# Segmented attention block with compressive memory, normalisation and small gating networks

A Trainium2 kernel in raw Bass, and a series of changes to it. Each change is traced through the code, then its result is given.

The kernel walks four pairs of batch rows, four segments per pair, as one step per segment: the first three pairs in a hardware loop and the last pair unrolled. In each step the tensor engine projects the next segment, computes masked scores, reads values and the memory `M`, and transposes rows, while the scalar engine evacuates banks and takes exponentials, the vector engine does maxima, divisions, statistics and updates of `M`, and the pool engine does the feature map, gating and residual. Two PSUM banks, `t_bank[0]` and `t_bank[1]`, are shared by a fixed list of jobs, and `t_job` turns a job name into a bank and a running number. Every engine that uses these banks must meet its jobs in that list's order, with `t_full` counting fills and `t_free` counting releases. Every other hand-over goes through a counting semaphore with increments attached to the producing instruction, apart from a few starting counts given by `sem_inc`.

## The inputs

The reference program's inputs, by name, type and shape:

~~~text
L0_attn_x: float32 [8, 512, 256]
L0_attn_Wq: float32 [256, 1024]
L0_attn_Wk: float32 [256, 1024]
L0_attn_Wv: float32 [256, 1024]
L0_attn_Wo: float32 [1024, 256]
L0_attn_betas: float32 [1, 16, 1, 64]
L0_attn_memory0: float32 [1, 16, 64, 64]
L0_attn_z0: float32 [1, 16, 1, 64]
L0_ffn_cn_w1: float32 [256, 256]
L0_ffn_cn_b1: float32 [256]
L0_ffn_cn_w2: float32 [256, 128]
L0_ffn_cn_b2: float32 [128]
L0_ffn_cn_w3: float32 [128, 64]
L0_ffn_cn_b3: float32 [64]
L0_ffn_cn_w4: float32 [64, 1]
L0_ffn_cn_b4: float32 [1]
L0_ffn_gc_w1: float32 [256, 128]
L0_ffn_gc_b1: float32 [128]
L0_ffn_gc_w2: float32 [128, 64]
L0_ffn_gc_b2: float32 [64]
L0_ffn_gc_w3: float32 [64, 1]
L0_ffn_gc_b3: float32 [1]
L0_ffn_adaptive_range: float32 [1]
~~~

## The kernel

This version passes the check below. Parts that the changes do not touch are left out, as marked.

~~~python
from contextlib import ExitStack
import concourse.bass as bass
from concourse import mybir
ALU = mybir.AluOpType
ACT = mybir.ActivationFunctionType
AX = mybir.AxisListType
F32 = mybir.dt.float32
F16 = mybir.dt.float16
BF16 = mybir.dt.bfloat16
P = 128
B, S, D = 8, 512, 256
H, DK, LSEG = 16, 64, 128
NSEG = S // LSEG
C = H * DK // DK
PAIRS = B // 2
NT = PAIRS * NSEG
TILE = 2 * D
UNITS = 2 * H
GROUPS = 4
GU = UNITS // GROUPS
GP = GU // 2
DV1 = DK + 1
VS = DK + 4
EPS = 1e-5
SCALE = DK ** -0.5
MASKED = -1e30
KT = D // P
CYCLES = 3
BASE, GMIX, TMIX = 0.1, 0.7, 0.3
NB = 512
STEP_JOBS = ["Q1", "K1", "A0", "A1", "A2", "A3", "Y", "Q2", "K2", "N", "U0a", "U0b", "U1a", "U1b",
             "Q3", "K3", "F", "U2a", "U2b", "Q0", "K0", "U3a", "U3b"]
BODY_JOBS = [(s, j) for s in range(NSEG) for j in STEP_JOBS if s < NSEG - 1 or j[0] != "U"]
LAST_JOBS = ([(s, j) for s, j in BODY_JOBS if not (s >= NSEG - 2 and j == "N")
              and not (s == NSEG - 1 and j in ("Q0", "K0"))]
             + [(NSEG, j) for j in ("A0", "A1", "A2", "A3", "Y", "F")])
PRO_JOBS = 4
assert len(BODY_JOBS) % 2 == 0 and BODY_JOBS[-2:] == [(NSEG - 1, "Q0"), (NSEG - 1, "K0")]
def t_job(bp, s, name):
    if s == -1:
        bp, s = bp - 1, NSEG - 1
    jobs = LAST_JOBS if isinstance(bp, int) and bp == PAIRS - 1 else BODY_JOBS
    n = jobs.index((s, name))
    return n % 2, PRO_JOBS // 2 + len(BODY_JOBS) // 2 * bp + n // 2
def infini_block_kernel(nc, x, Wq, Wk, Wv, Wo, betas, memory0, z0, cw1, cb1, cw2, cb2, cw3, cb3,
                        cw4, cb4, gw1, gb1, gw2, gb2, gw3, gb3, adaptive_range, out):
    ctx = ExitStack()
    with ctx:
        ctx.enter_context(nc.allow_non_contiguous_dma(reason="vectors onto partitions"))
        def sem(name):
            return ctx.enter_context(nc.semaphore(name))
        WORDS = 53200
        arena = ctx.enter_context(nc.sbuf_tensor("arena", [P, WORDS], F32))
        ps = ctx.enter_context(nc.psum_tensor("ps", [P, 8, 512], F32))
# ... lines 55 to 58 left out
        def alloc(words, dt=F32):
            off = top[0]
            top[0] += words
            assert top[0] <= WORDS, top[0]
            return at(off, words, dt)
        XT = alloc(KT * (B * S + 2 * P)).rearrange("p (k n) -> p k n", k=KT)
        xrow = [alloc(TILE) for _ in range(NSEG)]
        row = alloc(TILE)
        nrow = alloc(TILE)
        w16_off = top[0]
        W16 = [alloc(KT * 3 * 1024 // 2, F16).rearrange("p (k x n) -> p k x n", k=KT, x=6) for _ in range(2)]
        Wo_sb = alloc(8 * D).rearrange("p (j n) -> p j n", j=8)
        q0_off = top[0]
        q_pos = [alloc(UNITS * DK)]
        k_pos = [alloc(UNITS * DK)]
# ... lines 74 to 83 left out
        M = alloc(UNITS // 2 * 2 * DV1).rearrange("p (j h e) -> p j h e", j=UNITS // 2, h=2)
# ... lines 85 to 91 left out
        PT = alloc(GU * P).rearrange("p (h j i) -> p h j i", h=2, j=GP)
        Pr = alloc(GU * P).rearrange("p (h j i) -> p h j i", h=2, j=GP)
        AB = [alloc(2 * 4 * DK).rearrange("p (m u e) -> p m u e", m=2, u=4) for _ in range(2)]
# ... lines 95 to 190 left out
        x2_dram = nc.dram_tensor("x2_rows", (P, (NT + 1) * TILE), F32).ap()
# ... lines 192 to 224 left out
        def memory_stands(eng, bp, s, g):
            if s == 0:
                eng.wait_ge(m_reset, bp * 8 + 2 * (g + 1))
            else:
                for a in "ab":
                    b, n = t_job(bp, s - 1, f"U{g}{a}")
                    eng.wait_ge(t_free[b], n + 1)
        with nc.Block() as block:
            @block.sync
            def _(sp):
                for t in range(2):
                    for dst, src in blocks(xrow[t], x_rows, 0, t):
                        sp.dma_start(dst, src).then_inc(x_in[t], 16)
                for i, w in enumerate((Wq, Wk, Wv)):
                    sp.dma_start(w_raw[i], w.rearrange("(k p) n -> p k n", k=KT)).then_inc(w_in[i], 16)
                sp.dma_start(Wo_sb, Wo.rearrange("(j p) n -> p j n", p=P)).then_inc(c_in, 16)
                sp.dma_start(gate, betas.rearrange("a h b e -> (a b) (h e)").to_broadcast([P, H * DK])
                              ).then_inc(c_in, 16)
                for par in range(2):
                    sp.dma_start(M0[64 * par:64 * par + 64, :, 0:DK],
                                  memory0[0].rearrange("(j r) d e -> r d j e", r=2)[par]).then_inc(c_in, 16)
                    sp.dma_start(M0[64 * par:64 * par + 64, :, DK:DV1],
                                  z0[0].rearrange("(j r) a d -> r d j a", r=2)[par]).then_inc(c_in, 16)
                for dst, src in blocks(xrow[2], x_rows, 0, 2):
                    sp.dma_start(dst, src).then_inc(x_in[2], 16)
                def step(bp, s, load=True):
                    m = bp * NSEG + (s + 1)
                    sp.wait_ge(x2_done, m)
                    sp.dma_start(x2_dram[:, bass.ds((bp * NSEG + s) * TILE, TILE)], xrow[(s + 3) % 4]
                                 ).then_inc(x2_out, 16)
                    if load:
                        sp.wait_ge(x2_out, m * 16)
                        sp.wait_ge(x2n_done, m)
                        b, seg = (bp, 3) if s == 0 else (bp + 1, s - 1)
                        for dst, src in blocks(xrow[(s + 3) % 4], x_rows, b, seg):
                            sp.dma_start(dst, src).then_inc(x_in[(s + 3) % 4], 16)
                with sp.Fori(0, PAIRS - 1) as bp:
                    for s in range(NSEG):
                        step(bp, s)
                for s in range(NSEG):
                    step(PAIRS - 1, s, s == 0)
                sp.wait_ge(x_full, NT * 6)
                col = lambda v: v.rearrange("(p a) -> p a", a=1)
                for dst, src in (
# ... lines 269 to 273 left out
                        (ar, col(adaptive_range).to_broadcast([P, 1]))):
                    sp.dma_start(dst, src).then_inc(f_in, 16)
                sp.wait_ge(x2_done, NT + 1)
                sp.dma_start(x2_dram[:, NT * TILE:(NT + 1) * TILE], xrow[(NT - 1) % 4]).then_inc(x2_out, 16)
                sp.wait_ge(x2_out, (NT + 1) * 16)
                sp.wait_ge(pm_full, 8 * NT)
                sp.wait_ge(att_done, 8 * NT + 8)
                for bp in range(PAIRS):
                    sp.dma_start(xr[:, bp * NSEG * TILE:(bp + 1) * NSEG * TILE],
                                 x2_dram[:, (bp * NSEG + 1) * TILE:((bp + 1) * NSEG + 1) * TILE]).then_inc(xr_in, 16)
                for t in range(NT):
                    sp.wait_ge(o_done, t + 1)
                    for src, dst in blocks(xr[:, t * TILE:(t + 1) * TILE], out_rows, t // NSEG, t % NSEG):
                        sp.dma_start(dst, src).then_inc(out_st, 16)
                sp.wait_ge(out_st, 16 * 4 * NT)
            @block.gpsimd
            def _(pool):
# ... lines 291 to 300 left out
                pool.affine_select(out=maskS, in_=maskS, compare_op=ALU.is_ge, fill=MASKED, base=0,
                                   pattern=[[0, GP], [-1, P]], channel_multiplier=1).then_inc(consts, 1)
                pool.memset(M, 0.0).then_inc(init, 1)
                pool.memset(att, 0.0).then_inc(init, 1)
                pool.memset(xrow[3], 0.0).then_inc(init, 1)
                pool.memset(v_pos[0].rearrange("p (u e) -> p u e", u=UNITS)[:, :, DK:DV1], 1.0).then_inc(init, 1)
                def deviation(rs, mv, stat, done, n):
                    pool.wait_ge(stat, n * 4)
                    pool.tensor_tensor(rs, mv[:, :, 1], eps, ALU.add).then_inc(done, 1)
                    pool.wait_ge(done, n * 2 - 1)
                    pool.tensor_tensor(rs, rs, mhalf, ALU.pow).then_inc(done, 1)
                for t in range(2):
                    deviation(n_rs, n_mv, n_stat, n_rstd, t + 1)
                pool.wait_ge(g_exp, 1)
                pool.tensor_scalar(gate, gate, 1.0, None, ALU.add).then_inc(g_done, 1)
                pool.wait_ge(w_lo, 6)
                pool.memset(v_pos[1].rearrange("p (u e) -> p u e", u=UNITS)[:, :, DK:DV1], 1.0).then_inc(init, 1)
                def elu_k(bp, s, g):
                    n = 4 * s + g
                    dst = sk[:, g * GU * DK:(g + 1) * GU * DK]
                    pool.wait_ge(ek_done, bp * 16 + n + 1)
                    pool.tensor_tensor(dst, dst, k_pos[s % 2][:, g * GU * DK:(g + 1) * GU * DK],
                                       ALU.add).then_inc(sk_part, 1)
                    pool.wait_ge(sk_part, bp * 16 + n + 1)
                    pool.tensor_tensor(dst, dst, ek, ALU.add).then_inc(sk_done, 1)
# ... lines 326 to 341 left out
                def y_dev(bp, s):
                    deviation(r_rs, r_mv, y_stat, y_rstd, bp * NSEG + (s + 1))
                def residual(bp, s):
                    m = bp * NSEG + (s + 1)
                    pool.wait_ge(yn_done, m)
                    x2 = xrow[(s + 3) % 4]
                    pool.tensor_tensor(x2, x2, row, ALU.add).then_inc(x2_done, 1)
                def x2_dev(bp, s):
                    deviation(r_rs, r_mv, x2_stat, x2_rstd, bp * NSEG + (s + 1))
                def step(bp, s, ahead=True):
                    elu_k(bp, s, 0)
                    elu_k(bp, s, 1)
                    gated(bp, s, 0, 0)
                    gated(bp, s, 0, 1)
                    if ahead:
                        deviation(n_rs, n_mv, n_stat, n_rstd, bp * NSEG + (s + 3))
                    y_dev(bp, s)
                    elu_k(bp, s, 2)
                    residual(bp, s)
                    gated(bp, s, 1, 0)
                    x2_dev(bp, s)
                    gated(bp, s, 1, 1)
                    elu_k(bp, s, 3)
                    gated(bp, s, 2, 0)
                    gated(bp, s, 2, 1)
                    gated(bp, s, 3, 0)
                    gated(bp, s, 3, 1)
                pool.wait_ge(init, 5)
                pool.sem_inc(att_done, 8)
                pool.sem_inc(sk_done, 1)
# ... lines 372 to 407 left out
                        finish(bb - 1)
                    if bb < PAIRS - 1:
                        update((CYCLES - 1) * B + bb * 2, bb)
                finish(PAIRS - 1)
            @block.scalar
            def _(act):
                def weights(i):
                    act.wait_ge(w_in[i], 16)
                    for k in range(KT):
                        act.activation(W16[0][:, k, 2 * i:2 * i + 2, :].rearrange("p s (d c) -> p (s d) c", c=C),
                                       w_raw[i][:, k, :].rearrange("p (c d) -> p d c", c=C),
                                       ACT.Copy).then_inc(w_hi, 1)
                def take_n(job, par, n):
                    b, k = job
                    act.wait_ge(t_full[b], k + 1)
                    act.activation(xcur[par][:, 0, :, :].rearrange("p k r -> p (k r)"), t_bank[b],
                                   ACT.Copy).then_inc(hi_done, 1)
                take_n((0, 0), 0, 1)
                weights(0)
                take_n((1, 0), 1, 2)
                weights(1)
                weights(2)
                act.wait_ge(c_in, 96)
                act.activation(gate, gate, ACT.Exp, scale=-1.0).then_inc(g_exp, 1)
                act.wait_ge(init, 1)
                for g in range(GROUPS):
                    for par in range(2):
                        p = slice(64 * par, 64 * par + 64)
                        act.activation(M[p, GP * g:GP * g + GP, par, :],
                                       M0[p, GP * g % (H // 2):GP * g % (H // 2) + GP, :],
                                       ACT.Copy).then_inc(m_reset, 1)
                def take_q(bp, s, g):
                    b, n = t_job(bp, s, f"Q{g}")
                    G = 4 * s + g + (4 if g == 0 else 0)
                    act.wait_ge(t_full[b], n + 1)
                    act.activation(qhT[g % 2].rearrange("p j i -> p (j i)"), t_bank[b], ACT.Copy).then_inc(qk_act, 1)
                    act.activation(eq, t_bank[b], ACT.Relu, scale=-1.0).then_inc(qk_act, 1)
                    act.wait_ge(qk_act, bp * 64 + 4 * G + 2)
                    act.activation(eq, eq, ACT.Exp, scale=-1.0).then_inc(qk_act, 1)
                    b, n = t_job(bp, s, f"K{g}")
                    act.wait_ge(t_full[b], n + 1)
                    act.activation(khT[g % 2].rearrange("p j i -> p (j i)"), t_bank[b], ACT.Copy).then_inc(qk_act, 1)
                def exp_k(bp, s, g):
                    n = 4 * s + g
                    cols = slice(g * GU * DK, (g + 1) * GU * DK)
                    if g == 0:
                        act.wait_ge(x_free, bp * 24 + 6 * s + 4)
                    memory_stands(act, bp, s, g)
                    act.activation(sk[:, cols], k_pos[s % 2][:, cols], ACT.Relu, scale=-1.0).then_inc(rk_done, 1)
                    act.wait_ge(rk_done, bp * 16 + n + 1)
                    act.wait_ge(sk_done, bp * 16 + (n + 1))
                    act.activation(ek, sk[:, cols], ACT.Exp, scale=-1.0).then_inc(ek_done, 1)
                def probs(bp, s, g):
                    G = 4 * s + g
                    for par in range(2):
                        act.wait_ge(m_done, bp * 64 + (4 * G + 2 * par + 2))
                        for j in range(GP):
                            last = act.activation(Pr[:, par, j, :], s_bank[:, par, j * P:(j + 1) * P], ACT.Exp,
                                                  scale=SCALE, bias=shift[:, par, j:j + 1])
                        last.then_inc(e_done, 1)
                def take_p(bp, s, g):
                    act.wait_ge(pt_full, bp * 16 + 4 * s + g + 1)
                    act.activation(PT.rearrange("p h j i -> p (h j i)"), s_bank.rearrange("p h n -> p (h n)"),
                                   ACT.Copy).then_inc(p_done, 1)
                def take_a(job, i):
                    b, n = job
                    act.wait_ge(t_full[b], n + 1)
                    act.activation(attT[:, i // 2, 4 * (i % 2):4 * (i % 2) + 4, :].rearrange("p j r -> p (j r)"),
                                   t_bank[b], ACT.Copy).then_inc(t_free[b], 1)
                def take_y(job):
                    b, n = job
                    act.wait_ge(t_full[b], n + 1)
                    act.activation(row, t_bank[b], ACT.Copy).then_inc(t_free[b], 1)
                def take_f(job, t):
                    b, n = job
                    act.wait_ge(t_full[b], n + 1)
                    act.activation(XT[:, :, xt_cols(t)], t_bank[b].rearrange("p (k r) -> p k r", k=KT),
                                   ACT.Copy).then_inc(xt_done, 1)
                def step(bp, s, ahead=True, last=False):
                    exp_k(bp, s, 0)
                    probs(bp, s, 0)
                    take_p(bp, s, 0)
                    take_q(bp, s, 1)
                    exp_k(bp, s, 1)
                    take_a(t_job(bp, s, "A0"), 0)
                    take_a(t_job(bp, s, "A1"), 1)
                    probs(bp, s, 1)
                    take_a(t_job(bp, s, "A2"), 2)
                    take_a(t_job(bp, s, "A3"), 3)
                    take_p(bp, s, 1)
                    take_y(t_job(bp, s, "Y"))
                    take_q(bp, s, 2)
                    exp_k(bp, s, 2)
                    if ahead:
                        take_n(t_job(bp, s, "N"), s % 2, bp * NSEG + (s + 3))
                    probs(bp, s, 2)
                    take_p(bp, s, 2)
                    take_q(bp, s, 3)
                    exp_k(bp, s, 3)
                    take_f(t_job(bp, s, "F"), bp * NSEG + (s - 1))
                    probs(bp, s, 3)
                    take_p(bp, s, 3)
                    if not last:
                        take_q(bp, s, 0)
                act.sem_inc(p_done, 1)
                take_q(0, -1, 0)
                with act.Fori(0, PAIRS - 1) as bp:
                    for s in range(NSEG):
                        step(bp, s)
                for s in range(NSEG):
                    step(PAIRS - 1, s, s < NSEG - 2, s == NSEG - 1)
                def net(half, layer):
                    cols = net_in[half][0]
# ... lines 521 to 559 left out
                def layers(n, half=None, last=None):
                    layer1(n, half)
                    layer2(n)
                    layers34(n, last)
                def normalise(t):
                    act.wait_ge(f_nb_done, t + 1)
                    if t >= 4:
                        act.wait_ge(o_done, t - 3)
                    for w in range(2):
                        act.activation(fn[t % 4][:, w * D:(w + 1) * D], back_bank[t % 4][:, w * D:(w + 1) * D],
                                       ACT.Identity, scale=f_rs[t % 4][:, w:w + 1],
                                       bias=f_nb[t % 4][:, w:w + 1]).then_inc(fn_done, 1)
                act.wait_ge(f_in, 16 * 15)
                act.activation(w4r[0:64], ones[0:64], ACT.Copy, scale=w4[0:64]).then_inc(rep_done, 1)
                act.activation(g3r[0:64], ones[0:64], ACT.Copy, scale=g3[0:64]).then_inc(rep_done, 1)
                layer1(0, 0)
                for i in range(4):
# ... lines 577 to 592 left out
            def _(dve):
                def rows_stats(st, mv, src, done, n):
                    for w in range(2):
                        dve.bn_stats(st[:, w, :], src[:, w * D:(w + 1) * D]).then_inc(done, 1)
                    dve.wait_ge(done, n * 4 - 2)
                    dve.memset(spare, 0.0)
                    for w in range(2):
                        dve.bn_aggr(mv[:, w, :], st[:, w, :]).then_inc(done, 1)
                def normalise(dst, src, mv, rs):
                    for w in range(2):
                        last = dve.tensor_scalar(dst[:, w * D:(w + 1) * D], src[:, w * D:(w + 1) * D],
                                                 mv[:, w, 0:1], rs[:, w:w + 1], ALU.subtract, ALU.mult)
                    return last
                def n_stats(r, loads, n):
                    dve.wait_ge(x_in[r], loads)
                    rows_stats(n_st, n_mv, xrow[r], n_stat, n)
                def n_norm(r, n):
                    dve.wait_ge(n_rstd, n * 2)
                    normalise(nrow, xrow[r], n_mv, n_rs).then_inc(xn_done, 1)
                def split(job, par, n):
                    b, _ = job
                    dve.wait_ge(hi_done, n)
                    hi, lo = (xcur[par][:, i, :, :].rearrange("p k r -> p (k r)") for i in range(2))
                    dve.tensor_tensor(lo, t_bank[b], hi, ALU.subtract).then_inc(t_free[b], 1)
                def reset(g):
                    j0 = GP * g % (H // 2)
                    for par in range(2):
                        p = slice(64 * par, 64 * par + 64)
                        dve.tensor_copy(M[p, GP * g:GP * g + GP, par, :],
                                        M0[p, j0:j0 + GP, :]).then_inc(m_reset, 1)
                def low_weights(i):
                    for k in range(KT):
                        hi, lo = (W16[n][:, k, 2 * i:2 * i + 2, :].rearrange("p s (d c) -> p (s d) c", c=C)
                                  for n in range(2))
                        dve.wait_ge(w_hi, 2 * i + k + 1)
                        dve.tensor_tensor(lo, w_raw[i][:, k, :].rearrange("p (c d) -> p d c", c=C), hi,
                                          ALU.subtract).then_inc(w_lo, 1)
                n_stats(0, 64, 1)
                n_norm(0, 1)
                n_stats(1, 64, 2)
                split((0, 0), 0, 1)
                n_norm(1, 2)
                low_weights(0)
                split((1, 0), 1, 2)
                low_weights(1)
                def take_x(bp, s, i, first=False):
                    n = 6 if not first else 0
                    par = 0 if first else (s + 1) % 2
                    dve.wait_ge(x_full, bp * 24 + 6 * s + n + i + 1)
                    if not first and i == 2:
                        dve.wait_ge(sk_done, bp * 16 + (4 * s + 1))
                    dst = (q_pos, k_pos, v_pos)[i // 2][par].rearrange("p (u e) -> p e u", u=UNITS)
                    d0 = 32 * (i % 2)
                    bank = first_banks[i] if first else x_bank
                    dve.transpose(dst[:, d0:d0 + 32, :],
                                  bank.rearrange("p w (d c) -> p d w c", c=C)).then_inc(x_free, 1)
                def take_q(bp, s, g):
                    b, n = t_job(bp, s, f"Q{g}")
                    G = 4 * s + g + (4 if g == 0 else 0)
                    T = t_bank[b]
                    f = lambda a: a.rearrange("p j i -> p (j i)")
                    dve.wait_ge(qk_act, bp * 64 + 4 * G + 3)
                    dve.scalar_tensor_tensor(f(sqT[g % 2]), T, 1.0, eq, ALU.add, ALU.max)
                    dve.tensor_tensor(f(qlT[g % 2]), T, f(qhT[g % 2]), ALU.subtract).then_inc(t_free[b], 1)
                    b, n = t_job(bp, s, f"K{g}")
                    dve.wait_ge(qk_act, bp * 64 + 4 * G + 4)
                    dve.tensor_tensor(f(klT[g % 2]), t_bank[b], f(khT[g % 2]), ALU.subtract).then_inc(t_free[b], 1)
                def maxima(bp, s, g):
                    G = 4 * s + g
                    dve.wait_ge(s_full, bp * 16 + G + 1)
                    for par in range(2):
                        dve.tensor_reduce(negm[:, par, :], s_bank[:, par, :].rearrange("p (j i) -> p j i", j=GP),
                                          AX.X, ALU.max, negate=True).then_inc(m_done, 1)
                        dve.wait_ge(m_done, bp * 64 + (4 * G + 2 * par + 1))
                        dve.tensor_scalar(shift[:, par, :], negm[:, par, :], SCALE, None,
                                          ALU.mult).then_inc(m_done, 1)
                def divide(bp, s, g, half):
                    n = 8 * s + 2 * g + half
                    rd = pm_bank[:, :, 0:4 * DV1].rearrange("p m (u e) -> p m u e", u=4)
                    dve.wait_ge(pm_full, bp * 32 + n + 1)
                    dve.reciprocal(rr, rd[:, :, :, DK]).then_inc(rr_done, 1)
                    dve.wait_ge(rr_done, bp * 32 + n + 1)
                    dve.wait_ge(att_done, bp * 32 + n + 7)
                    dve.tensor_tensor(AB[half], rd[:, :, :, 0:DK],
                                      rr.rearrange("p m (u a) -> p m u a", a=1).to_broadcast([P, 2, 4, DK]),
                                      ALU.mult).then_inc(pm_free, 1)
                def remember(bp, s, g, last=False):
                    if s == NSEG - 1:
                        if last:
                            return
                        dve.wait_ge(pm_full, bp * 32 + 8 * s + 2 * g + 2)
                        reset(g)
                        return
                    for a in range(2):
                        b, n = t_job(bp, s, f"U{g}{'ab'[a]}")
                        T = t_bank[b][:, 0:4 * DV1].rearrange("p (j h e) -> p j h e", j=2, h=2)
                        dve.wait_ge(t_full[b], n + 1)
                        for par in range(2):
                            p = slice(64 * par, 64 * par + 64)
                            m = M[p, GP * g + 2 * a:GP * g + 2 * a + 2, par, :]
                            last = dve.tensor_tensor(m, T[p, :, par, :], m, ALU.add)
                        last.then_inc(t_free[b], 1)
                def y_norm(bp, s):
                    m = bp * NSEG + (s + 1)
                    dve.wait_ge(y_rstd, m * 2)
                    normalise(row, row, r_mv, r_rs).then_inc(yn_done, 1)
                def x2_norm(bp, s):
                    m = bp * NSEG + (s + 1)
                    dve.wait_ge(x2_rstd, m * 2)
                    normalise(row, xrow[(s + 3) % 4], r_mv, r_rs).then_inc(x2n_done, 1)
                def y_stats(bp, s):
                    m = bp * NSEG + (s + 1)
                    b, n = t_job(bp, s, "Y")
                    dve.wait_ge(t_free[b], n + 1)
                    rows_stats(r_st, r_mv, row, y_stat, m)
                def x2_stats(bp, s):
                    m = bp * NSEG + (s + 1)
                    dve.wait_ge(x2_done, m)
                    rows_stats(r_st, r_mv, xrow[(s + 3) % 4], x2_stat, m)
                def seq_sums(bp, s):
# ... lines 713 to 716 left out
                    dve.tensor_reduce(dst.rearrange("p (k y) -> p k y", k=KT),
                                      t_bank[b].rearrange("p (k r y h) -> p k y r h", k=KT, y=2, h=H),
                                      AX.XY, ALU.add).then_inc(t_free[b], 1)
                    if s != 1:
                        dve.wait_ge(t_free[b], n + 1)
                        if s == 2:
                            b, n = t_job(bp, 1, "F")
                            dve.wait_ge(t_free[b], n + 1)
                        else:
                            dve.wait_ge(gs_done, bp * 3 + (1 if s == 0 else s))
                        to = gacc if s in (2, 3) else gsum[:, bass.ds(bp * 4 if s == 0 else PAIRS * 4, 4)]
                        dve.tensor_tensor(to, gacc, gpart, ALU.add).then_inc(gs_done, 1)
# ... lines 729 to 734 left out
                def step(bp, s, ahead=True, last=False):
                    maxima(bp, s, 0)
                    if not last:
                        take_x(bp, s, 0)
                    to_rows(bp * 32 + 8 * s + 8)
                    take_q(bp, s, 1)
                    if not last:
                        take_x(bp, s, 1)
                    divide(bp, s, 0, 0)
                    maxima(bp, s, 1)
                    divide(bp, s, 0, 1)
                    if not last:
                        take_x(bp, s, 2)
                    if ahead:
                        n_stats((s + 2) % 4, bp * 64 + 64 * (1 + (s + 2) // 4), bp * NSEG + (s + 3))
                    if ahead:
                        n_norm((s + 2) % 4, bp * NSEG + (s + 3))
                    y_stats(bp, s)
                    take_q(bp, s, 2)
                    divide(bp, s, 1, 0)
                    y_norm(bp, s)
                    if not last:
                        take_x(bp, s, 3)
                    if ahead:
                        split(t_job(bp, s, "N"), s % 2, bp * NSEG + (s + 3))
                    maxima(bp, s, 2)
                    remember(bp, s, 0, last)
                    divide(bp, s, 1, 1)
                    remember(bp, s, 1, last)
                    x2_stats(bp, s)
                    x2_norm(bp, s)
                    take_q(bp, s, 3)
                    if not last:
                        take_x(bp, s, 4)
                    divide(bp, s, 2, 0)
                    seq_sums(bp, s)
                    maxima(bp, s, 3)
                    divide(bp, s, 2, 1)
                    remember(bp, s, 2, last)
                    if not last:
                        take_q(bp, s, 0)
                    divide(bp, s, 3, 0)
                    if not last:
                        take_x(bp, s, 5)
                    divide(bp, s, 3, 1)
                    remember(bp, s, 3, last)
                dve.wait_ge(init, 4)
                dve.memset(gacc, 0.0).then_inc(gs_done, 1)
                dve.sem_inc(pm_free, 1)
                def gate_part(i):
                    dve.wait_ge(g_done, 1)
                    part = gate[:, i * H * DK // 4:(i + 1) * H * DK // 4]
                    dve.reciprocal(part, part).then_inc(g_done, 1)
                take_x(0, 0, 0, first=True)
                take_x(0, 0, 1, first=True)
                low_weights(2)
                take_x(0, 0, 2, first=True)
                gate_part(0)
                take_x(0, 0, 3, first=True)
                gate_part(1)
                take_q(0, -1, 0)
                gate_part(2)
                take_x(0, 0, 4, first=True)
                take_x(0, 0, 5, first=True)
                gate_part(3)
                with dve.Fori(0, PAIRS - 1) as bp:
                    for s in range(NSEG):
                        step(bp, s)
                for s in range(NSEG):
                    step(PAIRS - 1, s, s < NSEG - 2, s == NSEG - 1)
                def couple(half):
                    cols = net_in[half][0]
# ... lines 807 to 876 left out
            def _(pe):
                pe.wait_ge(consts, 9)
                def turn_rows(job, src, ready, n):
                    b, m = job
                    pe.wait_ge(ready, n)
                    if not (isinstance(m, int) and m == 0):
                        pe.wait_ge(t_free[b], m)
                    for w in range(2):
                        for k in range(KT):
                            last = pe.transpose(
                                t_bank[b].rearrange("p (k w r) -> p k w r", k=KT, w=2)[:, k, w, :],
                                src[:, w * D + k * P:w * D + (k + 1) * P], identf)
                    last.then_inc(t_full[b], 1)
                def project(bp, s, i, first=False):
                    par = 0 if first else (s + 1) % 2
                    if first and i == 0:
                        pe.wait_ge(t_free[0], 1)
                    if first:
                        pe.wait_ge(w_lo, 2 * (i // 2 + 1))
                    if first and i >= 2:
                        pe.wait_ge(x_free, i - 1)
                    elif not first:
                        pe.wait_ge(x_free, bp * 24 + (6 * s + i + 6))
                    bank = first_banks[i] if first else x_bank
                    xc = xcur[par]
                    for w in range(2):
                        n = 0
                        for k in range(KT):
                            for lx, lw in ((0, 0), (0, 1), (1, 0)):
                                last = pe.matmul(bank[:, w, :], xc[:, lx, k, w * P:(w + 1) * P],
                                                 W16[lw][:, k, i, :], start=(n == 0), stop=(n == 5))
                                n += 1
                    last.then_inc(x_full, 1)
                def turn(bp, s, g, which="QK"):
                    par = (s + (1 if g == 0 else 0)) % 2
                    for m in which:
                        src = {"Q": q_pos, "K": k_pos}[m]
                        b, n = t_job(bp, s, f"{m}{g}")
                        pe.wait_ge(t_free[b], n)
                        if g == 0:
                            pe.wait_ge(x_free, bp * 24 + 6 * (s + 1) + (2 if m == "Q" else 4))
                        for j in range(GP):
                            u = GU * g + 2 * j
                            last = pe.transpose(t_bank[b][:, j * P:(j + 1) * P],
                                                src[par][:, u * DK:(u + 2) * DK], identf)
                        last.then_inc(t_full[b], 1)
                def scores(bp, s, g):
                    G = 4 * s + g
                    for m in "QK":
                        b, n = t_job(bp, s - 1 if g == 0 else s, f"{m}{g}")
                        pe.wait_ge(t_free[b], n + 1)
                    pe.wait_ge(p_done, bp * 16 + G + 1)
                    for par in range(2):
                        pe.matmul(s_bank[:, par, :], identb, maskS, start=True, stop=False)
                    for j in range(GP):
                        for n, (a, c) in enumerate(((qhT, khT), (qhT, klT), (qlT, khT))):
                            for par in range(2):
                                p = slice(64 * par, 64 * par + 64)
                                last = pe.matmul(s_bank[:, par, j * P:(j + 1) * P], a[g % 2][p, j, :],
                                                 c[g % 2][p, j, :], start=False,
                                                 stop=(j == GP - 1 and n == 2))
                    last.then_inc(s_full, 1)
                def turn_probs(bp, s, g):
                    G = 4 * s + g
                    for par in range(2):
                        pe.wait_ge(e_done, bp * 32 + 2 * G + par + 1)
                        for j in range(GP):
                            last = pe.transpose(s_bank[:, par, j * P:(j + 1) * P], Pr[:, par, j, :], identf)
                    last.then_inc(pt_full, 1)
                def read_out(bp, s, g, half):
                    n = 8 * s + 2 * g + half
                    v = v_pos[s % 2].rearrange("p (u e) -> p u e", u=UNITS)
                    pe.wait_ge(p_done, bp * 16 + 4 * s + g + 2)
                    if g == 0:
                        pe.wait_ge(x_free, bp * 24 + 6 * s + 6)
                    pe.wait_ge(pm_free, bp * 32 + n + 1)
                    for u in range(4):
                        j, par = 2 * half + u // 2, u % 2
                        pe.matmul(pm_bank[:, 0, u * DV1:(u + 1) * DV1], PT[:, par, j, :],
                                  v[:, GU * g + 2 * j + par, 0:DV1], start=True, stop=True)
                    memory_stands(pe, bp, s, g)
                    for a in range(2):
                        j = 2 * half + a
                        last = pe.matmul(pm_bank[:, 1, a * 2 * DV1:(a + 1) * 2 * DV1], sqT[g % 2][:, j, :],
                                         M[:, GP * g + j, :, :], start=True, stop=True)
                    last.then_inc(pm_full, 1)
                def remember(bp, s, g):
                    if s == NSEG - 1:
                        return
                    v = v_pos[s % 2].rearrange("p (u e) -> p u e", u=UNITS)
                    pe.wait_ge(sk_done, bp * 16 + (4 * s + g + 2))
                    for a in range(2):
                        b, n = t_job(bp, s, f"U{g}{'ab'[a]}")
                        pe.wait_ge(t_free[b], n)
                        for i in range(2):
                            u = GU * g + 4 * a + 2 * i
                            last = pe.matmul(t_bank[b][:, i * 2 * DV1:(i + 1) * 2 * DV1],
                                             sk[:, u * DK:(u + 2) * DK], v[:, u:u + 2, 0:DV1],
                                             start=True, stop=True)
                        last.then_inc(t_full[b], 1)
                def turn_att(job, i, n):
                    b, k = job
                    pe.wait_ge(nat_done, n)
                    pe.wait_ge(t_free[b], k)
                    for a in range(4):
                        j = 4 * (i % 2) + a
# ... lines 983 to 986 left out
                def project_out(job, turned):
                    b, k = job
                    stored = {a: n + 1 for a, n in turned if a != b}
                    for a, n in stored.items():
                        pe.wait_ge(t_free[a], n)
                    pe.wait_ge(t_free[b], k)
                    for w in range(2):
                        for j in range(8):
# ... lines 995 to 997 left out
                def step(bp, s, ahead=True, last=False):
# ... lines 999 to 1016 left out
                    project_out(t_job(bp, s, "Y"), [t_job(bp, s, a) for a in ("A2", "A3")])
                    turn(bp, s, 2, "Q")
                    read_out(bp, s, 1, 0)
                    turn(bp, s, 2, "K")
                    if not last:
                        project(bp, s, 3)
                    if ahead:
                        turn_rows(t_job(bp, s, "N"), nrow, xn_done, bp * NSEG + (s + 3))
                    scores(bp, s, 2)
                    remember(bp, s, 0)
                    read_out(bp, s, 1, 1)
                    remember(bp, s, 1)
                    turn_probs(bp, s, 2)
                    turn(bp, s, 3)
                    if not last:
                        project(bp, s, 4)
                    read_out(bp, s, 2, 0)
                    turn_rows(t_job(bp, s, "F"), row, x2n_done, bp * NSEG + (s + 1))
                    scores(bp, s, 3)
                    remember(bp, s, 2)
                    read_out(bp, s, 2, 1)
                    turn_probs(bp, s, 3)
                    if not last:
                        turn(bp, s, 0)
                    if not last:
                        project(bp, s, 5)
                    read_out(bp, s, 3, 0)
                    remember(bp, s, 3)
                    read_out(bp, s, 3, 1)
                for t in range(2):
                    turn_rows((t, 0), nrow, xn_done, t + 1)
                for i in range(4):
                    project(0, 0, i, first=True)
                turn(0, -1, 0)
                for i in range(4, 6):
                    project(0, 0, i, first=True)
                pe.wait_ge(c_in, 96)
                with pe.Fori(0, PAIRS - 1) as bp:
                    for s in range(NSEG):
                        step(bp, s)
                for s in range(NSEG):
                    step(PAIRS - 1, s, s < NSEG - 2, s == NSEG - 1)
                def net(half, layer):
                    cols, pairs = net_in[half]
                    z = net_bank[half][:, cols]
                    if layer == 0:
                        pe.wait_ge(gs_done, 3 * (PAIRS - 1) + 2 if half == 0 else 3 * PAIRS + 2)
                        b, n = net_job[half]
                        pe.wait_ge(t_free[b], n + half)
                        for k in range(KT):
                            last = pe.matmul(z, g1[:, k, :], gsum_k[:, k, pairs, :], start=(k == 0), stop=(k == 1))
# ... lines 1068 to 1150 left out
_INS = ['L0_attn_x', 'L0_attn_Wq', 'L0_attn_Wk', 'L0_attn_Wv', 'L0_attn_Wo', 'L0_attn_betas', 'L0_attn_memory0',
# ... lines 1152 to 1154 left out
_OUTS = [((8, 512, 256), 'float32')]
def kernel(**inputs):
# ... lines 1157 to 1162 left out
    for name in _INS:
        a = _np.ascontiguousarray(inputs[name])
        arrays[f"in_{name}_dram"] = a
        args.append(nc.dram_tensor(f"in_{name}_dram", a.shape, _mybir.dt.from_np(a.dtype), kind="ExternalInput").ap())
    for i, (shape, dtype) in enumerate(_OUTS):
        dt = _mybir.dt.from_np(_np.dtype(dtype))
        args.append(nc.dram_tensor(f"out_{i}_dram", shape, dt, kind="ExternalOutput").ap())
# ... lines 1170 to 1174 left out
~~~

## The check

Each version is built for the chip and then run in the instruction-level simulator with its race detector on. The run must end, and the outputs must be finite and agree with the reference within bounds. A version can fail by a data race (a PSUM bank conflict among them), a semaphore race, a deadlock, NaN or inf, wrong values, a read of memory that it has not written, or a refusal by the build. The simulator fills memory that was never written with NaN and refuses most reads of bytes that still belong to an earlier tile.

## Change 1, to the kernel above

~~~diff
--- before.py
+++ after.py
@@ -237,14 +237,6 @@
                         sp.dma_start(dst, src).then_inc(x_in[t], 16)
                 for i, w in enumerate((Wq, Wk, Wv)):
                     sp.dma_start(w_raw[i], w.rearrange("(k p) n -> p k n", k=KT)).then_inc(w_in[i], 16)
-                sp.dma_start(Wo_sb, Wo.rearrange("(j p) n -> p j n", p=P)).then_inc(c_in, 16)
-                sp.dma_start(gate, betas.rearrange("a h b e -> (a b) (h e)").to_broadcast([P, H * DK])
-                              ).then_inc(c_in, 16)
-                for par in range(2):
-                    sp.dma_start(M0[64 * par:64 * par + 64, :, 0:DK],
-                                  memory0[0].rearrange("(j r) d e -> r d j e", r=2)[par]).then_inc(c_in, 16)
-                    sp.dma_start(M0[64 * par:64 * par + 64, :, DK:DV1],
-                                  z0[0].rearrange("(j r) a d -> r d j a", r=2)[par]).then_inc(c_in, 16)
                 for dst, src in blocks(xrow[2], x_rows, 0, 2):
                     sp.dma_start(dst, src).then_inc(x_in[2], 16)
                 def step(bp, s, load=True):
@@ -311,10 +303,10 @@
                     pool.tensor_tensor(rs, rs, mhalf, ALU.pow).then_inc(done, 1)
                 for t in range(2):
                     deviation(n_rs, n_mv, n_stat, n_rstd, t + 1)
+                pool.wait_ge(w_lo, 6)
+                pool.memset(v_pos[1].rearrange("p (u e) -> p u e", u=UNITS)[:, :, DK:DV1], 1.0).then_inc(init, 1)
                 pool.wait_ge(g_exp, 1)
                 pool.tensor_scalar(gate, gate, 1.0, None, ALU.add).then_inc(g_done, 1)
-                pool.wait_ge(w_lo, 6)
-                pool.memset(v_pos[1].rearrange("p (u e) -> p u e", u=UNITS)[:, :, DK:DV1], 1.0).then_inc(init, 1)
                 def elu_k(bp, s, g):
                     n = 4 * s + g
                     dst = sk[:, g * GU * DK:(g + 1) * GU * DK]
@@ -411,6 +403,15 @@
                 finish(PAIRS - 1)
             @block.scalar
             def _(act):
+                act.wait_ge(x_in[1], 64)
+                act.dma_start(Wo_sb, Wo.rearrange("(j p) n -> p j n", p=P)).then_inc(c_in, 16)
+                act.dma_start(gate, betas.rearrange("a h b e -> (a b) (h e)").to_broadcast([P, H * DK])
+                              ).then_inc(c_in, 16)
+                for par in range(2):
+                    act.dma_start(M0[64 * par:64 * par + 64, :, 0:DK],
+                                  memory0[0].rearrange("(j r) d e -> r d j e", r=2)[par]).then_inc(c_in, 16)
+                    act.dma_start(M0[64 * par:64 * par + 64, :, DK:DV1],
+                                  z0[0].rearrange("(j r) a d -> r d j a", r=2)[par]).then_inc(c_in, 16)
                 def weights(i):
                     act.wait_ge(w_in[i], 16)
                     for k in range(KT):
@@ -423,19 +424,11 @@
                     act.activation(xcur[par][:, 0, :, :].rearrange("p k r -> p (k r)"), t_bank[b],
                                    ACT.Copy).then_inc(hi_done, 1)
                 take_n((0, 0), 0, 1)
-                weights(0)
                 take_n((1, 0), 1, 2)
-                weights(1)
-                weights(2)
+                for i in range(3):
+                    weights(i)
                 act.wait_ge(c_in, 96)
                 act.activation(gate, gate, ACT.Exp, scale=-1.0).then_inc(g_exp, 1)
-                act.wait_ge(init, 1)
-                for g in range(GROUPS):
-                    for par in range(2):
-                        p = slice(64 * par, 64 * par + 64)
-                        act.activation(M[p, GP * g:GP * g + GP, par, :],
-                                       M0[p, GP * g % (H // 2):GP * g % (H // 2) + GP, :],
-                                       ACT.Copy).then_inc(m_reset, 1)
                 def take_q(bp, s, g):
                     b, n = t_job(bp, s, f"Q{g}")
                     G = 4 * s + g + (4 if g == 0 else 0)
@@ -632,8 +625,8 @@
                 n_stats(1, 64, 2)
                 split((0, 0), 0, 1)
                 n_norm(1, 2)
+                split((1, 0), 1, 2)
                 low_weights(0)
-                split((1, 0), 1, 2)
                 low_weights(1)
                 def take_x(bp, s, i, first=False):
                     n = 6 if not first else 0
@@ -789,14 +782,18 @@
                 take_x(0, 0, 1, first=True)
                 low_weights(2)
                 take_x(0, 0, 2, first=True)
+                take_x(0, 0, 3, first=True)
                 gate_part(0)
-                take_x(0, 0, 3, first=True)
+                take_q(0, -1, 0)
                 gate_part(1)
-                take_q(0, -1, 0)
-                gate_part(2)
                 take_x(0, 0, 4, first=True)
                 take_x(0, 0, 5, first=True)
+                gate_part(2)
                 gate_part(3)
+                dve.wait_ge(init, 5)
+                dve.wait_ge(c_in, 96)
+                for g in range(GROUPS):
+                    reset(g)
                 with dve.Fori(0, PAIRS - 1) as bp:
                     for s in range(NSEG):
                         step(bp, s)
@@ -1025,8 +1022,8 @@
                     scores(bp, s, 2)
                     remember(bp, s, 0)
                     read_out(bp, s, 1, 1)
+                    turn_probs(bp, s, 2)
                     remember(bp, s, 1)
-                    turn_probs(bp, s, 2)
                     turn(bp, s, 3)
                     if not last:
                         project(bp, s, 4)
~~~

The change issues the Wo, betas, memory0 and z0 loads from the scalar engine, moves the first copy of M0 into M to the vector engine, and reorders prologue work and one remember call. Two things are to be checked: whether reset(g) runs after M's memset and the M0 loads and before M's readers, and whether the reordered waits on w_lo, g_exp, g_done and hi_done contain no cycle.

`pool.memset(M, 0.0)` gives the first of five `init` increments, and `dve.wait_ge(init, 5)` stands ahead of the `reset(g)` loop. The six loads on the scalar queue each add 16 to `c_in`, so `dve.wait_ge(c_in, 96)` needs all of them whole; the Trainium skill, "DMA: Bandwidth & Descriptors", counts a transfer as landed only at its full 16. The loop adds 2 to `m_reset` per group, and `memory_stands` asks for `bp * 8 + 2 * (g + 1)`, 2 to 8 for the first pair. Memset, loads, copies and readers form one chain.

`n_norm(1, 2)` follows a `split` that needs only `hi_done` 1, so `take_n((1, 0), 1, 2)` gets its rows and `hi_done` reaches 2. `weights(i)` waits on `w_in` alone and brings `w_hi` to 6. `low_weights(2)` precedes `gate_part(0)`, so `w_lo` reaches 6, and the pool passes it and `g_exp` and gives `g_done`. `turn_probs(bp, s, 2)` needs `maxima(bp, s, 2)`, which precedes the vector engine's `remember(bp, s, 1, last)`. None of these waits looks at later work.

Verdict: it passes the check.

Result: the version passed the check.

## Change 2, on top of change 1

~~~diff
--- before.py
+++ after.py
@@ -28,8 +28,8 @@
 CYCLES = 3
 BASE, GMIX, TMIX = 0.1, 0.7, 0.3
 NB = 512
-STEP_JOBS = ["Q1", "K1", "A0", "A1", "A2", "A3", "Y", "Q2", "K2", "N", "U0a", "U0b", "U1a", "U1b",
-             "Q3", "K3", "F", "U2a", "U2b", "Q0", "K0", "U3a", "U3b"]
+STEP_JOBS = ["Q1", "K1", "A0", "A1", "A2", "A3", "Y", "Q2", "K2", "U0a", "U0b", "U1a", "U1b",
+             "Q3", "K3", "F", "U2a", "U2b", "N", "Q0", "K0", "U3a", "U3b"]
 BODY_JOBS = [(s, j) for s in range(NSEG) for j in STEP_JOBS if s < NSEG - 1 or j[0] != "U"]
 LAST_JOBS = ([(s, j) for s, j in BODY_JOBS if not (s >= NSEG - 2 and j == "N")
               and not (s == NSEG - 1 and j in ("Q0", "K0"))]
@@ -64,7 +64,6 @@
         XT = alloc(KT * (B * S + 2 * P)).rearrange("p (k n) -> p k n", k=KT)
         xrow = [alloc(TILE) for _ in range(NSEG)]
         row = alloc(TILE)
-        nrow = alloc(TILE)
         w16_off = top[0]
         W16 = [alloc(KT * 3 * 1024 // 2, F16).rearrange("p (k x n) -> p k x n", k=KT, x=6) for _ in range(2)]
         Wo_sb = alloc(8 * D).rearrange("p (j n) -> p j n", j=8)
@@ -491,14 +490,14 @@
                     take_y(t_job(bp, s, "Y"))
                     take_q(bp, s, 2)
                     exp_k(bp, s, 2)
-                    if ahead:
-                        take_n(t_job(bp, s, "N"), s % 2, bp * NSEG + (s + 3))
                     probs(bp, s, 2)
                     take_p(bp, s, 2)
                     take_q(bp, s, 3)
                     exp_k(bp, s, 3)
                     take_f(t_job(bp, s, "F"), bp * NSEG + (s - 1))
                     probs(bp, s, 3)
+                    if ahead:
+                        take_n(t_job(bp, s, "N"), s % 2, bp * NSEG + (s + 3))
                     take_p(bp, s, 3)
                     if not last:
                         take_q(bp, s, 0)
@@ -601,7 +600,7 @@
                     rows_stats(n_st, n_mv, xrow[r], n_stat, n)
                 def n_norm(r, n):
                     dve.wait_ge(n_rstd, n * 2)
-                    normalise(nrow, xrow[r], n_mv, n_rs).then_inc(xn_done, 1)
+                    normalise(row, xrow[r], n_mv, n_rs).then_inc(xn_done, 1)
                 def split(job, par, n):
                     b, _ = job
                     dve.wait_ge(hi_done, n)
@@ -740,16 +739,12 @@
                         take_x(bp, s, 2)
                     if ahead:
                         n_stats((s + 2) % 4, bp * 64 + 64 * (1 + (s + 2) // 4), bp * NSEG + (s + 3))
-                    if ahead:
-                        n_norm((s + 2) % 4, bp * NSEG + (s + 3))
                     y_stats(bp, s)
                     take_q(bp, s, 2)
                     divide(bp, s, 1, 0)
                     y_norm(bp, s)
                     if not last:
                         take_x(bp, s, 3)
-                    if ahead:
-                        split(t_job(bp, s, "N"), s % 2, bp * NSEG + (s + 3))
                     maxima(bp, s, 2)
                     remember(bp, s, 0, last)
                     divide(bp, s, 1, 1)
@@ -762,8 +757,12 @@
                     divide(bp, s, 2, 0)
                     seq_sums(bp, s)
                     maxima(bp, s, 3)
+                    if ahead:
+                        n_norm((s + 2) % 4, bp * NSEG + (s + 3))
                     divide(bp, s, 2, 1)
                     remember(bp, s, 2, last)
+                    if ahead:
+                        split(t_job(bp, s, "N"), s % 2, bp * NSEG + (s + 3))
                     if not last:
                         take_q(bp, s, 0)
                     divide(bp, s, 3, 0)
@@ -790,7 +789,6 @@
                 take_x(0, 0, 5, first=True)
                 gate_part(2)
                 gate_part(3)
-                dve.wait_ge(init, 5)
                 dve.wait_ge(c_in, 96)
                 for g in range(GROUPS):
                     reset(g)
@@ -1017,8 +1015,6 @@
                     turn(bp, s, 2, "K")
                     if not last:
                         project(bp, s, 3)
-                    if ahead:
-                        turn_rows(t_job(bp, s, "N"), nrow, xn_done, bp * NSEG + (s + 3))
                     scores(bp, s, 2)
                     remember(bp, s, 0)
                     read_out(bp, s, 1, 1)
@@ -1032,6 +1028,8 @@
                     scores(bp, s, 3)
                     remember(bp, s, 2)
                     read_out(bp, s, 2, 1)
+                    if ahead:
+                        turn_rows(t_job(bp, s, "N"), row, xn_done, bp * NSEG + (s + 3))
                     turn_probs(bp, s, 3)
                     if not last:
                         turn(bp, s, 0)
@@ -1041,7 +1039,7 @@
                     remember(bp, s, 3)
                     read_out(bp, s, 3, 1)
                 for t in range(2):
-                    turn_rows((t, 0), nrow, xn_done, t + 1)
+                    turn_rows((t, 0), row, xn_done, t + 1)
                 for i in range(4):
                     project(0, 0, i, first=True)
                 turn(0, -1, 0)
~~~

The change removes nrow, has n_norm and the N turn_rows use row, moves the N job after U2b on every engine, and drops the vector engine's later init wait. Two things are to be checked: whether each value in row is fully read before x2_norm, n_norm or take_y overwrites it, and whether the remaining waits order the memsets of M and v_pos[1] before their dependents.

In a step `row` is written by `take_y`, `y_norm`, `x2_norm` and `n_norm`. `x2_norm` waits for `x2_rstd`, which follows `x2_stats` and so `x2_done`, the end of the pool's read in `residual`. `n_norm` stands after `maxima(bp, s, 3)`, which waits for `scores(bp, s, 3)`; the tensor engine issues that after F's `turn_rows`, and the Trainium skill, "TensorE: Matmul & The Clock Gate", has matmuls complete in program order. `take_n` waits for N's `t_full` and precedes the next `take_y` on the scalar queue; where `ahead` is false, `take_f` does the same for F. In the prologue `split((0, 0), 0, 1)` holds `n_norm(1, 2)` until `hi_done` 1.

The fifth `init` increment needs `w_lo` 6, and `low_weights(2)` stands behind `dve.wait_ge(init, 4)`. So those four increments are the memsets of `M`, `att`, `xrow[3]` and `v_pos[0]`, all ahead of `reset(g)`. For `v_pos[1]`, the pool seeds `att_done` only after `pool.wait_ge(init, 5)`. The first `divide` needs `att_done` 7, and `read_out` in step 1 needs `pm_free` 9, which takes eight divides.

Verdict: it passes the check.

Result: the version passed the check.

## Change 3, on top of change 2

~~~diff
--- before.py
+++ after.py
@@ -29,13 +29,13 @@
 BASE, GMIX, TMIX = 0.1, 0.7, 0.3
 NB = 512
 STEP_JOBS = ["Q1", "K1", "A0", "A1", "A2", "A3", "Y", "Q2", "K2", "U0a", "U0b", "U1a", "U1b",
-             "Q3", "K3", "F", "U2a", "U2b", "N", "Q0", "K0", "U3a", "U3b"]
+             "Q3", "K3", "F", "U2a", "U2b", "Q0", "K0", "N", "U3a", "U3b"]
 BODY_JOBS = [(s, j) for s in range(NSEG) for j in STEP_JOBS if s < NSEG - 1 or j[0] != "U"]
 LAST_JOBS = ([(s, j) for s, j in BODY_JOBS if not (s >= NSEG - 2 and j == "N")
               and not (s == NSEG - 1 and j in ("Q0", "K0"))]
              + [(NSEG, j) for j in ("A0", "A1", "A2", "A3", "Y", "F")])
 PRO_JOBS = 4
-assert len(BODY_JOBS) % 2 == 0 and BODY_JOBS[-2:] == [(NSEG - 1, "Q0"), (NSEG - 1, "K0")]
+assert len(BODY_JOBS) % 2 == 0 and BODY_JOBS[-3:] == [(NSEG - 1, j) for j in ("Q0", "K0", "N")]
 def t_job(bp, s, name):
     if s == -1:
         bp, s = bp - 1, NSEG - 1
@@ -423,7 +423,6 @@
                     act.activation(xcur[par][:, 0, :, :].rearrange("p k r -> p (k r)"), t_bank[b],
                                    ACT.Copy).then_inc(hi_done, 1)
                 take_n((0, 0), 0, 1)
-                take_n((1, 0), 1, 2)
                 for i in range(3):
                     weights(i)
                 act.wait_ge(c_in, 96)
@@ -496,13 +495,14 @@
                     exp_k(bp, s, 3)
                     take_f(t_job(bp, s, "F"), bp * NSEG + (s - 1))
                     probs(bp, s, 3)
+                    take_p(bp, s, 3)
+                    if not last:
+                        take_q(bp, s, 0)
                     if ahead:
                         take_n(t_job(bp, s, "N"), s % 2, bp * NSEG + (s + 3))
-                    take_p(bp, s, 3)
-                    if not last:
-                        take_q(bp, s, 0)
                 act.sem_inc(p_done, 1)
                 take_q(0, -1, 0)
+                take_n(t_job(0, -1, "N"), 1, 2)
                 with act.Fori(0, PAIRS - 1) as bp:
                     for s in range(NSEG):
                         step(bp, s)
@@ -624,7 +624,6 @@
                 n_stats(1, 64, 2)
                 split((0, 0), 0, 1)
                 n_norm(1, 2)
-                split((1, 0), 1, 2)
                 low_weights(0)
                 low_weights(1)
                 def take_x(bp, s, i, first=False):
@@ -761,13 +760,13 @@
                         n_norm((s + 2) % 4, bp * NSEG + (s + 3))
                     divide(bp, s, 2, 1)
                     remember(bp, s, 2, last)
+                    if not last:
+                        take_q(bp, s, 0)
+                    divide(bp, s, 3, 0)
+                    if not last:
+                        take_x(bp, s, 5)
                     if ahead:
                         split(t_job(bp, s, "N"), s % 2, bp * NSEG + (s + 3))
-                    if not last:
-                        take_q(bp, s, 0)
-                    divide(bp, s, 3, 0)
-                    if not last:
-                        take_x(bp, s, 5)
                     divide(bp, s, 3, 1)
                     remember(bp, s, 3, last)
                 dve.wait_ge(init, 4)
@@ -785,10 +784,12 @@
                 gate_part(0)
                 take_q(0, -1, 0)
                 gate_part(1)
+                split(t_job(0, -1, "N"), 1, 2)
                 take_x(0, 0, 4, first=True)
                 take_x(0, 0, 5, first=True)
                 gate_part(2)
                 gate_part(3)
+                dve.wait_ge(init, 5)
                 dve.wait_ge(c_in, 96)
                 for g in range(GROUPS):
                     reset(g)
@@ -884,8 +885,9 @@
                     last.then_inc(t_full[b], 1)
                 def project(bp, s, i, first=False):
                     par = 0 if first else (s + 1) % 2
-                    if first and i == 0:
-                        pe.wait_ge(t_free[0], 1)
+                    if i == 0:
+                        b, n = (0, 0) if first else t_job(bp, s - 1, "N")
+                        pe.wait_ge(t_free[b], n + 1)
                     if first:
                         pe.wait_ge(w_lo, 2 * (i // 2 + 1))
                     if first and i >= 2:
@@ -907,7 +909,8 @@
                     for m in which:
                         src = {"Q": q_pos, "K": k_pos}[m]
                         b, n = t_job(bp, s, f"{m}{g}")
-                        pe.wait_ge(t_free[b], n)
+                        if not (isinstance(n, int) and n == 0):
+                            pe.wait_ge(t_free[b], n)
                         if g == 0:
                             pe.wait_ge(x_free, bp * 24 + 6 * (s + 1) + (2 if m == "Q" else 4))
                         for j in range(GP):
@@ -1028,21 +1031,21 @@
                     scores(bp, s, 3)
                     remember(bp, s, 2)
                     read_out(bp, s, 2, 1)
+                    turn_probs(bp, s, 3)
+                    if not last:
+                        turn(bp, s, 0)
+                    if not last:
+                        project(bp, s, 5)
+                    read_out(bp, s, 3, 0)
                     if ahead:
                         turn_rows(t_job(bp, s, "N"), row, xn_done, bp * NSEG + (s + 3))
-                    turn_probs(bp, s, 3)
-                    if not last:
-                        turn(bp, s, 0)
-                    if not last:
-                        project(bp, s, 5)
-                    read_out(bp, s, 3, 0)
+                    read_out(bp, s, 3, 1)
                     remember(bp, s, 3)
-                    read_out(bp, s, 3, 1)
-                for t in range(2):
-                    turn_rows((t, 0), row, xn_done, t + 1)
+                turn_rows((0, 0), row, xn_done, 1)
                 for i in range(4):
                     project(0, 0, i, first=True)
                 turn(0, -1, 0)
+                turn_rows(t_job(0, -1, "N"), row, xn_done, 2)
                 for i in range(4, 6):
                     project(0, 0, i, first=True)
                 pe.wait_ge(c_in, 96)
~~~

The change moves the N job after K0 in steps and prologue, adds a t_free wait to project, and puts the last read_out before remember(bp, s, 3). Two things are to be checked: whether t_job's prologue indices match the order and counts of t_full and t_free on every engine, and whether project reads xcur only after split has finished and before take_n rewrites it.

`BODY_JOBS` has 84 entries, three segments of 23 and one of 15, and ends with Q0, K0, N at indices 81, 82, 83. `t_job` for `(0, -1)` gives them (1, 0), (0, 1), (1, 1); with the row job (0, 0) these are the four of `PRO_JOBS`. The tensor, scalar and vector engines all meet them in that order. Q0 skips a wait on an unused bank, K0 waits for `t_free[0]` 1 from the first `split`, and N for `t_free[1]` 1 from `take_q`. In steps all three have Q0, K0, N, with U3 next on the tensor and vector engines, and the vector engine already issues `divide(bp, s, 3, 1)` before its last `remember`.

`project` in step s reads `xcur[(s + 1) % 2]`, filled by N of step s - 1. Its `i == 0` call waits for `t_free` at that job's `n + 1`, raised by `split` writing the low half after `hi_done`; for step 0 of the first pair this is `t_free[1]` 2. The next rewrite is `take_n` in step s + 1, which waits for an N transposed after all of step s's `project` matmuls, and matmuls complete in program order.

Verdict: it passes the check.

Result: the version passed the check.

## Change 4, on top of change 2

~~~diff
--- before.py
+++ after.py
@@ -770,7 +770,7 @@
                         take_x(bp, s, 5)
                     divide(bp, s, 3, 1)
                     remember(bp, s, 3, last)
-                dve.wait_ge(init, 4)
+                dve.wait_ge(init, 5)
                 dve.memset(gacc, 0.0).then_inc(gs_done, 1)
                 dve.sem_inc(pm_free, 1)
                 def gate_part(i):
~~~

The change raises the vector engine's wait on init, placed before the memset of gacc, from 4 to 5. Two things are to be checked: whether the fifth init increment, issued after the pool's wait on w_lo, can arrive without any vector work placed after this wait, and whether the vector work ahead of low_weights(2) lets every engine that feeds w_lo proceed.

The first four `init` increments are the pool's memsets of `M`, `att`, `xrow[3]` and `v_pos[0]`. The fifth is the memset of `v_pos[1]`, issued after `pool.wait_ge(w_lo, 6)`. Only `low_weights` raises `w_lo`, twice per call. Ahead of `dve.wait_ge(init, 5)` stand `low_weights(0)` and `low_weights(1)`, which bring `w_lo` to 4; `low_weights(2)` stands behind it. The vector engine waits for `init` 5 from the pool, the pool waits for `w_lo` 6, and the missing two increments are behind the vector engine's own wait. The circle is closed.

`weights(2)` on the scalar engine needs only `w_in[2]`, so `w_hi` 6 is there and that feeder is not stopped. The vector work ahead of `low_weights(2)`, however, is `take_x(0, 0, 0, first=True)` and its successor, also behind the wait. `x_free` stays 0, so the tensor engine finishes `project` for 0 and 1 and stops in the third at `x_free` 1. Q0 is job (0, 1) and is never transposed, so the scalar engine's `take_q(0, -1, 0)` waits for `t_full[0]` 2 with 1 counted. All four compute engines stand still.

Verdict: it deadlocks.

Result: the version deadlocked.

~~~text
DeadlockException: Deadlock detected!
simulate(): machine quiescent with 36 timeline(s) still parked — deadlock:
  core 0 I-1492: parked on SemWait { wait: SyncWait { sync_type: semaphore, id: 129, ant_name: Some("t_full0"), wait_mode: sem_ge_imm, wait_value: Some(2), wait_reg: None }, receive_overhead_ns: 8 }
  core 0 I-1493: parked on DeviceAcquire { device: Engine { engine: Activation, component: WAIT_STAGE }, role: OTHER, parts: DeviceParts { mask: 65535, mode: 0 } }
  core 0 I-1495: parked on DeviceAcquire { device: Engine { engine: Activation, component: WAIT_STAGE }, role: OTHER, parts: DeviceParts { mask: 65535, mode: 0 } }
  core 0 I-1497: parked on DeviceAcquire { device: Engine { engine: Activation, component: WAIT_STAGE }, role: OTHER, parts: DeviceParts { mask: 65535, mode: 0 } }
[cut]
~~~

## Change 5, on top of change 1

~~~diff
--- before.py
+++ after.py
@@ -28,7 +28,7 @@
 CYCLES = 3
 BASE, GMIX, TMIX = 0.1, 0.7, 0.3
 NB = 512
-STEP_JOBS = ["Q1", "K1", "A0", "A1", "A2", "A3", "Y", "Q2", "K2", "N", "U0a", "U0b", "U1a", "U1b",
+STEP_JOBS = ["Q1", "K1", "A0", "A1", "A2", "A3", "Y", "Q2", "K2", "U0a", "U0b", "N", "U1a", "U1b",
              "Q3", "K3", "F", "U2a", "U2b", "Q0", "K0", "U3a", "U3b"]
 BODY_JOBS = [(s, j) for s in range(NSEG) for j in STEP_JOBS if s < NSEG - 1 or j[0] != "U"]
 LAST_JOBS = ([(s, j) for s, j in BODY_JOBS if not (s >= NSEG - 2 and j == "N")
@@ -342,11 +342,11 @@
                     deviation(r_rs, r_mv, x2_stat, x2_rstd, bp * NSEG + (s + 1))
                 def step(bp, s, ahead=True):
                     elu_k(bp, s, 0)
+                    if ahead:
+                        deviation(n_rs, n_mv, n_stat, n_rstd, bp * NSEG + (s + 3))
                     elu_k(bp, s, 1)
                     gated(bp, s, 0, 0)
                     gated(bp, s, 0, 1)
-                    if ahead:
-                        deviation(n_rs, n_mv, n_stat, n_rstd, bp * NSEG + (s + 3))
                     y_dev(bp, s)
                     elu_k(bp, s, 2)
                     residual(bp, s)
@@ -423,10 +423,11 @@
                     act.wait_ge(t_full[b], k + 1)
                     act.activation(xcur[par][:, 0, :, :].rearrange("p k r -> p (k r)"), t_bank[b],
                                    ACT.Copy).then_inc(hi_done, 1)
+                weights(0)
                 take_n((0, 0), 0, 1)
+                weights(1)
                 take_n((1, 0), 1, 2)
-                for i in range(3):
-                    weights(i)
+                weights(2)
                 act.wait_ge(c_in, 96)
                 act.activation(gate, gate, ACT.Exp, scale=-1.0).then_inc(g_exp, 1)
                 def take_q(bp, s, g):
@@ -491,9 +492,9 @@
                     take_y(t_job(bp, s, "Y"))
                     take_q(bp, s, 2)
                     exp_k(bp, s, 2)
+                    probs(bp, s, 2)
                     if ahead:
                         take_n(t_job(bp, s, "N"), s % 2, bp * NSEG + (s + 3))
-                    probs(bp, s, 2)
                     take_p(bp, s, 2)
                     take_q(bp, s, 3)
                     exp_k(bp, s, 3)
@@ -748,11 +749,11 @@
                     y_norm(bp, s)
                     if not last:
                         take_x(bp, s, 3)
-                    if ahead:
-                        split(t_job(bp, s, "N"), s % 2, bp * NSEG + (s + 3))
                     maxima(bp, s, 2)
                     remember(bp, s, 0, last)
                     divide(bp, s, 1, 1)
+                    if ahead:
+                        split(t_job(bp, s, "N"), s % 2, bp * NSEG + (s + 3))
                     remember(bp, s, 1, last)
                     x2_stats(bp, s)
                     x2_norm(bp, s)
@@ -1017,11 +1018,11 @@
                     turn(bp, s, 2, "K")
                     if not last:
                         project(bp, s, 3)
-                    if ahead:
-                        turn_rows(t_job(bp, s, "N"), nrow, xn_done, bp * NSEG + (s + 3))
                     scores(bp, s, 2)
                     remember(bp, s, 0)
                     read_out(bp, s, 1, 1)
+                    if ahead:
+                        turn_rows(t_job(bp, s, "N"), nrow, xn_done, bp * NSEG + (s + 3))
                     turn_probs(bp, s, 2)
                     remember(bp, s, 1)
                     turn(bp, s, 3)
~~~

The change places the N job between U0b and U1a, issues the pool's n_rstd deviation before elu_k(bp, s, 1), and interleaves weights with take_n in the prologue. Two things are to be checked: whether n_stat can reach the pool's count without elu_k(bp, s, 1) or this step's gated calls, and whether every engine handles N in its new STEP_JOBS position without a circular wait.

The pool's count is filled by `n_stats`. Ahead of it on the vector engine, two `divide` calls need `att_done` at `bp * 32` plus 8s + 7 and 8s + 8, and `take_x(bp, s, 2)` needs `sk_done` at `bp * 16 + (4 * s + 1)`. The pool seeds these with 8 and 1; `sp.wait_ge(att_done, 8 * NT + 8)` shows 8 more per step, and four `elu_k` calls add 4. Earlier steps supply them. Of the pool's work in this step, the scalar engine's `exp_k(bp, s, 1)` needs only `elu_k(bp, s, 0)`, still ahead of `deviation`. `project`, `scores`, `turn_probs` and `read_out` wait on no pool count.

In step 0, N is index 11, so bank 1, number 42bp + 7. `turn_rows` follows `remember(bp, s, 0)` and waits for U0a's release, issued on the vector engine ahead of `split`. `take_n` follows `probs(bp, s, 2)`, which needs `maxima(bp, s, 2)`, also ahead of `split`. `divide(bp, s, 1, 1)` needs a `read_out` ahead of `turn_rows`. U1 follows N everywhere. The interleaved `weights` wait only on `w_in`, so `hi_done` still reaches 1 and 2.

Verdict: it passes the check.

Result: the version passed the check.
